# A change to a kernel

A Trainium2 kernel in raw Bass. Each change is traced through the code before it is run; then its result is given, and at the end why.

## The inputs

The reference program's inputs, by name, type and shape:

~~~text
L0_attn_x: float32 [8, 256, 128]
L0_attn_w_qkv: float32 [384, 128]
L0_attn_w_out: float32 [128, 128]
L0_ffn_w_gate_w: float32 [128, 8]
L0_ffn_w_gate_b: float32 [8]
L0_ffn_W1: float32 [8, 128, 32]
L0_ffn_b1: float32 [8, 32]
L0_ffn_W2: float32 [8, 32, 128]
L0_ffn_b2: float32 [8, 128]
L1_attn_w_kv_down: float32 [128, 128]
L1_attn_w_kv_up: float32 [128, 2048]
L1_attn_w_q: float32 [128, 1024]
L1_attn_w_out: float32 [1024, 128]
L1_ffn_w_in: float32 [512, 128]
L1_ffn_w_out: float32 [128, 256]
L1_ffn_w1: float32 [512, 128]
L1_ffn_w2: float32 [8, 128, 256]
L1_ffn_wg: float32 [2, 128]
L1_ffn_we: float32 [8, 128]
L1_ffn_gb: float32 [2]
L1_ffn_eb: float32 [8]
~~~

## The kernel

This version passes the check below. Parts that the changes do not touch are left out, as marked.

~~~python
from contextlib import ExitStack
import concourse.bass as bass
from concourse import mybir
F32 = mybir.dt.float32
F32R = mybir.dt.float32r
BF16 = mybir.dt.bfloat16
ALU = mybir.AluOpType
ACT = mybir.ActivationFunctionType
AX_X = mybir.AxisListType.X
B, S, D = 8, 256, 128
C = S // 128
NT = B * C
LH, LD = 16, 8
E = 8
SUB = 32
K_TOP = S // 2
NH, HD = 16, 64
NP = NH // 2
HID = 256
LN_EPS = 1e-5
EPS = 1e-6
KV = LH * (LD + 1) * LD
CUTS = dict(hid=1024, exp=2048, ffn=256)
CHUNK = sum(CUTS.values()) // NT
PARTS = (slice(0, 4), slice(4, NT))
NK = B * NP
UW = D + 1
RING = 4
EXPERT_BANKS = (4, 5, 7, 4)
GATE = (slice(0, C * (B - 2)), slice(C * (B - 2), NT))
GATE_STEP = NP * (B - 2) + 4
GATE_PARTS = (4, 6, 2, 5, 6, 7)
GATE_LINKS = sum(GATE_PARTS)
def build(nc, x_in, wqkv0, wout0, wgate0, bgate0, w1_0, b1_0, w2_0, b2_0, wcut, wgate1, bgate1, wdt_in, wraw_in,
          c_ident, c_identb, c_causal, c_maskneg, c_expand, c_rows, c_desc, out):
    with ExitStack() as ctx:
        def sb(name, shape, dt=F32):
            return ctx.enter_context(nc.sbuf_tensor(name, shape, dt))
        def sem(name):
            return ctx.enter_context(nc.semaphore(name))
        X = sb("X", [128, NT, D])
        wqkv = sb("wqkv", [128, 3 * D])
        wo0 = sb("wo0", [128, D])
        wg0 = sb("wg0", [128, E])
        bg0 = sb("bg0", [128, E])
        w1a = sb("w1a", [128, 2, 128])
        b1a = sb("b1a", [128, 2])
# ... lines 48 to 53 left out
            parts[name] = (whi[:, at:at + cols], wlo[:, at:at + cols])
            at += cols
        whic, wloc = (w[:, :].rearrange("p (k c) -> p k c", k=NT) for w in (whi, wlo))
        (wh_hi, wh_lo), (we_hi, we_lo), (wf_hi, wf_lo) = (parts[n] for n in ("hid", "exp", "ffn"))
        wdt = sb("wdt", [128, D])
        fold = sb("fold", [128, 1 + NP])
        A_hi, A_lo, N_hi, N_lo = (sb(n, [128, NH * D], F32R) for n in ("A_hi", "A_lo", "N_hi", "N_lo"))
        kvT = sb("kvT", [128, 2, NP, D])
        made32 = sb("made32", [128, 2, 4, D])
        wg1 = sb("wg1", [128, 10])
        bg1 = sb("bg1", [128, 10])
        ident = sb("ident", [128, 128])
        identb = sb("identb", [128, 128], BF16)
        causal = sb("causal", [128, 128])
        maskneg = sb("maskneg", [128, 128], BF16)
        ones = sb("ones", [128, 128])
        expand = sb("expand", [B * E, B, 2 * 128], BF16)
        rows = sb("rows", [B * E, B])
        desc = sb("desc", [128, E])
        stats = sb("stats", [128, NT, 6])
        mv = sb("mv", [128, NT, 2])
        veps = sb("veps", [128, NT])
        rstd = sb("rstd", [128, NT])
        neghalf = sb("neghalf", [128, NT])
        rstd3 = rstd[:, :, None]
        xn = sb("xn", [128, C, D])
        xn2 = sb("xn2", [128, C, D])
        xT = sb("xT", [128, S])
# ... lines 82 to 103 left out
        hs = early[:, 0:B * 2 * S].rearrange("p (b n t) -> p b n t", b=B, n=2)
        hm = mid[:, 0:4 * S].rearrange("p (r n t) -> p r n t", r=2, n=2)
        b2b = mid[:, 4 * S:4 * S + B * D].rearrange("p (b d) -> p b d", b=B)
        x2_hi, x2_lo = sb("x2_hi", [128, B, S], F32R), sb("x2_lo", [128, B, S], F32R)
        q_hi, q_lo = (sb(n, [128, RING, 2, S], F32R) for n in ("q_hi", "q_lo"))
        U = sb("U", [128, RING * C * 4 * UW])
        u129 = U[:, :].rearrange("p (r c h d) -> p r c h d", r=RING, c=C, h=4)
        wraw = U[:, 0:4 * NH * HD].rearrange("p (n a) -> p n a", n=4)
        wk_raw, wv_raw = wraw[:, 0, :], wraw[:, 1, :]
        wq_raw, wo_raw = (wraw[:, n, :].rearrange("p (k a) -> p k a", k=NP) for n in (2, 3))
        warm = sb("warm", [1, 1])
        pT = sb("pT", [128, 2, 3 * S])
        negm = sb("negm", [128, 2, C, 2, 32])
        rden = sb("rden", [128, 2, 2, C, 1])
        x3_hi, x3_lo = x2_hi, x2_lo
        prod = early[:, 0:2048].rearrange("p (c e d) -> p c e d", c=C, e=E)
        th = early[:, 2080:3104].rearrange("p (n t) -> p n t", n=4)
        hg = early[:, 3104:4128].rearrange("p (n t) -> p n t", n=4)
        hT_hi, hT_lo = (r[:, :, :, :].rearrange("p (n a) h t -> p n (a h) t", n=2) for r in (q_hi, q_lo))
        sums = mid[:, :].rearrange("p (c a) -> p c a", c=C)
        acc4 = sums[:, :, 0:512].rearrange("p c (e d) -> p c e d", e=4)
        acc2 = sums[:, :, 512:768].rearrange("p c (e d) -> p c e d", e=2)
        acc1 = sums[:, :, 768:896]
        PS = ctx.enter_context(nc.psum_tensor("PS", [128, 8, 512], F32))
        PSf = PS[:, :, :].rearrange("p k c -> p (k c)")
        Y = PS[:, 5:7, 0:C * UW].rearrange("p h (c d) -> p h c d", c=C)
# ... lines 130 to 154 left out
        def chain(eng, name, base=0):
            count = [0]
            def link(ins, start=None, apart=False):
                count[0] += 1
                ins.then_inc(s[name], 1)
                value = (0 if start is None else start) + base + count[0]
                if apart:
                    wait_apart(eng, (name, value))
                else:
                    eng.wait_ge(s[name], value)
            return link, count
        def pipeline(eng, stages, per, total, peel, tail, last):
            def steps(b, count=per):
                for p in range(count):
                    for lag, stage in stages:
                        k = per * b + (p - lag)
                        if isinstance(k, int) and not 0 <= k < total:
                            continue
                        stage(k, (p - lag) % per, b + (p - lag) // per)
# ... lines 174 to 181 left out
        def chunks(eng, stages):
            for p in range(NT + 6):
                for lag, stage in stages:
                    k = p - lag
                    if 0 <= k < NT:
                        stage(k, k % C, k // C)
        def sequences(eng, stages):
            pipeline(eng, stages, 2, B, 2, 0, 1)
        def short(eng, stages):
            pipeline(eng, stages, 2, B, 2, 0, 3)
        def from_(k, n):
            return not isinstance(k, int) or k >= n
        def a_steps(eng, stages, first=-2, last=NK + 12):
            for i in range(first, last):
                for stage in stages:
                    stage(i)
# ... lines 198 to 208 left out
        def upto(n, most):
            return min(n, most) if isinstance(n, int) else n
        def mm3(pe, dst, w, m, start=True, stop=True, skip=False):
            pe.matmul(dst, w[0], m[1], start=start, stop=False, skip_group_check=skip)
            pe.matmul(dst, w[1], m[0], start=False, stop=False, skip_group_check=skip)
            return pe.matmul(dst, w[0], m[0], start=False, stop=stop, skip_group_check=skip)
        @block.sync
        def _(sp):
            for n in range(4):
                sp.dma_start(X[:, 4 * n:4 * n + 4, :], x_in[:, 4 * n:4 * n + 4, :]).then_inc(s[f"ld_x{n}"], 16)
                if n == 0:
                    for dst, src in ((ident, c_ident), (wqkv, wqkv0)):
                        sp.dma_start(dst[:], src).then_inc(s["ld_w0"], 16)
            for dst, src in ((causal, c_causal), (wo0, wout0), (wg0, wgate0)):
                sp.dma_start(dst[:], src).then_inc(s["ld_w0"], 16)
            for n in range(2):
                sp.dma_start(wstage[:, n, :], wcut[:, n, :]).then_inc(s[f"ld_st{n}"], 16)
            for dst, src in ((bg0, bgate0), (w1a, w1_0), (b1a, b1_0), (w2a, w2_0), (b2a, b2_0),
                             (expand, c_expand), (rows, c_rows), (identb, c_identb), (maskneg, c_maskneg),
                             (desc, c_desc), (wg1, wgate1), (bg1, bgate1)):
                sp.dma_start(dst[:], src).then_inc(s["ld_w1"], 16)
            sp.dma_start(wdt[:], wdt_in).then_inc(s["ld_w2"], 16)
            for n in range(4):
                sp.dma_start(wraw[:, n, :], wraw_in[:, n, :]).then_inc(s["ld_w2"], 16)
            with sp.Fori(1, B) as b:
                for c in range(C):
                    sp.wait_ge(s["w_split"], C * b + (c - 1))
                    sp.dma_start(wstage[:, c, :], wcut[:, C * b + c, :]).then_inc(s[f"ld_st{c}"], 16)
            with sp.Fori(0, B) as b:
                sp.wait_ge(s["f_y"], b + 1)
                sp.dma_start(out[:, b, :, :], X[:, :, :].rearrange("p (b c) d -> p b c d", c=C)[:, b, :, :]).then_inc(s["out_done"], 16)
# ... lines 240 to 242 left out
        gateb = gate[:, :, :].rearrange("p (b c) e -> p b c e", c=C)
        def made_part(i):
            return i // 4, 4 * (i % 4 // 2), i % 2
        def made_tiles(i):
            of_n, p0, e = made_part(i)
            pair = ((A_hi, A_lo), (N_hi, N_lo))[of_n]
            return [w[:, :].rearrange("p (k e a) -> p k e a", k=NP, e=2)[:, p0:p0 + 4, e, :] for w in pair]
        @block.gpsimd
        def _(pool):
            pool.memset(v9[:, :, LD, :], 1.0)
            pool.memset(ones[:], 1.0).then_inc(s["ones"], 1)
            pool.memset(xn2[:, :, 0:1], 1.0)
            pool.memset(negm[:], 0.0)
            pool.memset(self32[:], 0.0)
            pool.memset(neghalf[:], -0.5).then_inc(s["nh"], 1)
            pool.wait_ge(s["nh"], 1)
            def root(stage, n, T=slice(0, C)):
                pool.wait_ge(s[stage + "_va"], n)
                pool.tensor_tensor(rstd[:, T], veps[:, T], neghalf[:, T], ALU.pow).then_inc(s[stage + "_rs"], 1)
            def key_values(k, c, b):
                if c == 0 and from_(k, 4):
                    pool.wait_ge(s["s1_pre"], k - 2)
                if c == 1 and from_(k, 2):
                    pool.wait_ge(s["s1_pre"], k - 1)
                pool.wait_ge(s["s1_vs"], k + 1)
# ... lines 268 to 273 left out
            def cut_low(k, c, b):
                pool.wait_ge(s["w_hi"], k + 1)
                pool.tensor_tensor(wloc[:, k, :], wstage[:, c, :], whic[:, k, :].bitcast(F32), ALU.subtract).then_inc(s["w_split"], 1)
            def fold_out(k, c, b):
# ... lines 278 to 283 left out
                pool.tensor_tensor(wdt[:], wdt[:], fold[:, 0:1].broadcast_to([128, D]), ALU.subtract)
                pool.tensor_tensor(wq_raw, wq_raw, fold[:, 1:, None].broadcast_to([128, NP, D]), ALU.subtract).then_inc(s["m_fold"], 1)
            for part in range(2):
                root("s1", 1 + part, PARTS[part])
            chunks(pool, ((2, key_values), (2, cut_low), (2, fold_out)))
            for part in range(2):
                root("s1", 3 + part, PARTS[part])
            def made_low(i):
                pool.wait_ge(s["m_32"], i + 1)
                pool.wait_ge(s["m_hi"], i + 1)
                hi, lo = made_tiles(i)
                pool.tensor_tensor(lo, made32[:, i % 2], hi.bitcast(F32), ALU.subtract).then_inc(s["m_lo"], 1)
            for i in range(6):
                made_low(i)
            pool.wait_ge(s["ld_w1"], 16 * 12)
            pool.wait_ge(s["s3_h"], B)
            pool.memset(b2b, 0.0).then_inc(s["s3_b2"], 1)
            pool.wait_ge(s["s3_b2"], 1)
            pool.tensor_tensor(b2b[0:B * E], b2a[:, None, :].broadcast_to([B * E, B, D]), rows[:, :, None].broadcast_to([B * E, B, D]),
                               ALU.mult).then_inc(s["s3_b2"], 1)
            for i in range(6, 8):
                made_low(i)
            pool.wait_ge(s["m_p"], 8)
            pool.memset(u129[:, :, :, :, D:D + 1], 1.0).then_inc(s["ones"], 1)
            root("s3", 1, slice(C, 2 * C))
            def causal_zeros(i):
                if not 0 <= i < NK:
# ... lines 311 to 317 left out
            def root3(i):
                if i % NP == 0 and 0 < i <= NK:
                    root("a3", i // NP)
                if i % NP == 2 and i // NP < B - 1:
                    root("s3", i // NP + 2, slice(C, 2 * C))
            a_steps(pool, (causal_zeros, root3))
            def add_experts(b):
                for c in range(C):
                    n = C * b + c
                    pool.wait_ge(s["f_pr"], 2 * n + 2)
                    pool.tensor_tensor(acc4[:, c], prod[:, c, 0:4, :], prod[:, c, 4:8, :], ALU.add).then_inc(s["f_ad"], 1)
                    pool.wait_ge(s["f_ad"], 2 * n + 1)
                    pool.tensor_tensor(acc2[:, c], acc4[:, c, 0:2, :], acc4[:, c, 2:4, :], ALU.add).then_inc(s["f_ad"], 1)
                    if c == 0 and b >= 1:
                        pool.wait_ge(s["f_y"], b)
                    pool.wait_ge(s["f_ad"], 2 * n + 2)
                    pool.tensor_tensor(acc1[:, c], acc2[:, c, 0, :], acc2[:, c, 1, :], ALU.add).then_inc(s["f_s1"], 1)
            for b in range(B):
                add_experts(b)
        @block.scalar
        def _(act):
            def turned_output(k, c, b):
                act.wait_ge(s["s1_oT"], k + 1)
                if from_(k, 2):
                    act.wait_ge(s["s1_pr"], k - 1)
                act.copy(oT[:, 128 * c:128 * c + 128], PS[:, 6, 128:256]).then_inc(s["s1_oTs"], 1)
            def turned_tokens(k, c, b):
                act.wait_ge(s["s1_xT"], k + 1)
                if from_(k, 2):
                    act.wait_ge(s["s1_qkv"], k - 1)
                act.copy(xT[:, 128 * c:128 * c + 128], PS[:, 6, 0:128]).then_inc(s["s1_xTs"], 1)
            def exponentials(k, c, b):
                act.wait_ge(s["s1_qkv"], k + 1)
                act.activation(neg[:], PS[:, 7, 0:2 * D], ACT.Relu, scale=-1.0).then_inc(s["s1_rel"], 1)
                if from_(k, 2):
                    act.wait_ge(s["s1_kv"], k - 1)
                act.copy(v9[:, c, 0:LD, :], PS[:, 7, 2 * D:3 * D].rearrange("p (h e) -> p e h", h=LH)).then_inc(s["s1_vs"], 1)
                if from_(k, 2):
                    act.wait_ge(s["s1_phi"], k - 1)
                act.wait_ge(s["s1_rel"], k + 1)
                act.activation(ex[:, c, :], neg[:], ACT.Exp, scale=-1.0).then_inc(s["s1_exp"], 1)
            def cut_high(k, c, b):
                act.wait_ge(s[f"ld_st{c}"], 16 * (b + 1))
                act.copy(whic[:, k, :], wstage[:, c, :]).then_inc(s["w_hi"], 1)
            act.wait_ge(s["ones"], 1)
            chunks(act, ((1, turned_tokens), (5, turned_output), (1, exponentials), (2, cut_high)))
            def turned1(b, par, _):
                act.wait_ge(s["s1_x1T"], b + 1)
                if from_(b, 2):
                    act.wait_ge(s["s1_lg"], b - 1)
                act.copy((xT, oT)[par][:], PS[:, par, 0:S]).then_inc(s["s1_x1s"], 1)
                act.copy(x1T[:, b, :], PS[:, par, 0:S]).then_inc(s["s1_x1s"], 1)
            def logits1(b, par, _):
                act.wait_ge(s["s1_lg"], b + 1)
                act.copy(gateb[:, b, :, :], PS[:, 2 + par, 0:C * E].rearrange("p (c e) -> p c e", c=C)).then_inc(s["s1_lgs"], 1)
            sequences(act, ((0, turned1), (1, logits1)))
            act.wait_ge(s["s2_d"], 1)
            act.activation(gb_[:], ga[:], ACT.Exp).then_inc(s["s2_e"], 1)
            act.wait_ge(s["ld_w1"], 16 * 12)
            def gelu(b):
                act.wait_ge(s["s3_h"], b + 1)
                for half in range(2):
                    last = act.activation(hs[:, b, half, :], PS[:, 4 + b % 2, S * half:S * half + S], ACT.Gelu, bias=b1a[:, half:half + 1])
                last.then_inc(s["s3_g"], 1)
            def keys_values(i):
                act.wait_ge(s["m_kv"], i + 1)
                act.activation(kvT[:, i // 2, 4 * (i % 2):4 * (i % 2) + 4, :], PS[:, 6 + i % 2, :].rearrange("p (k a) -> p k a", k=4),
                               ACT.Copy, scale=1.0 if i // 2 else float(HD) ** -0.5).then_inc(s["m_kvs"], 1)
            def made_high(i):
                act.wait_ge(s["m_p"], i + 1)
                if i >= 2:
                    act.wait_ge(s["m_lo"], i - 1)
                ps = PS[:, 6 + i % 2, :].rearrange("p (k a) -> p k a", k=4)
                act.copy(made32[:, i % 2], ps).then_inc(s["m_32"], 1)
                act.copy(made_tiles(i)[0], ps).then_inc(s["m_hi"], 1)
            keys_values(0)
            keys_values(1)
# ... lines 395 to 404 left out
            act.activation(warm[:], ones[0:1, 0:1], ACT.Exp)
            def high_tokens(b, bank):
                act.wait_ge(s["s3_xT"], b + 1)
                act.copy(x2_hi[:, b, :], PS[:, bank, 0:S]).then_inc(s["s3_hi"], 1)
            high_tokens(0, 3)
            act.wait_ge(s["ones"], 2)
            def high_queries(i):
                k = i + 2
                if not 0 <= k < NK:
                    return
                act.wait_ge(s["a_q"], k + 1)
                if k >= RING:
                    act.wait_ge(s["a_st"], k - RING + 1)
                act.copy(q_hi[:, k % RING], PS[:, 0, :].rearrange("p (h t) -> p h t", h=2)).then_inc(s["a_qh"], 1)
            def exps(i):
                if not 0 <= i < NK:
                    return
                act.wait_ge(s["a_st"], i + 1)
                if i >= 2:
                    act.wait_ge(s["a_y"], i - 1)
                act.activation(pT[:, i % 2, :], PSf[:, 3 * 512:3 * 512 + 3 * S], ACT.Exp).then_inc(s["a_exp"], 1)
            def maxima(i):
                k = i + 1
                if not 0 <= k < NK:
                    return
                act.wait_ge(s["a_mT"], k + 1)
                act.wait_ge(s["a_ql"], k + 1)
                for c in range(C):
                    for h in range(2):
                        row = 32 * (2 * c + h)
                        last = act.copy(q_hi[0:1, k % RING, h, 128 * c:128 * c + 128], PS[row:row + 1, 1, 0:128])
                last.then_inc(s["a_mc"], 1)
            def keep_values(i):
                g = i + 2
                if not 0 <= g < NK:
                    return
                act.wait_ge(s["a_u"], g + 1)
                if g // 2 >= RING:
                    act.wait_ge(s["a_y"], 2 * (g // 2 - RING) + 2)
                act.copy(u129[:, g // 2 % RING, g % 2, :, 0:D], PS[:, 7, :].rearrange("p (h d) -> p h d", h=4)).then_inc(s["a_us"], 1)
            def turned3(b):
                act.wait_ge(s["a3_xT"], b + 1)
                if b >= 1:
                    act.wait_ge(s["a3_lg"], b)
                act.copy(xT[:], PS[:, 7, 0:S]).then_inc(s["a3_xs"], 1)
                act.copy(x3_hi[:, b, :], PS[:, 7, 0:S]).then_inc(s["a3_hi"], 1)
            def logits3(b):
                act.wait_ge(s["a3_lg"], b + 1)
                lg = PS[:, 7, 0:C * 10].rearrange("p (c e) -> p c e", c=C)
                act.copy(gateb[:, b, :, :], lg[:, :, 2:10])
                act.copy(gcb[:, b, :, 0:2], lg[:, :, 0:2]).then_inc(s["a3_lgs"], 1)
            def slot(i):
                work, b = next_slot(i)
                if work == "turn":
                    high_tokens(b, 7)
                if work == "turn3":
                    turned3(b)
                if work == "logits3":
                    logits3(b)
            def gate_exp(n, i):
                act.wait_ge(s["s5g_d"], 2 * n + i + 1)
                act.activation((gb_, gd)[i][:, GATE[n], :], ga[:, GATE[n], :], ACT.Exp).then_inc(s["s5g_e"], 1)
            def tanh(b, par):
                act.wait_ge(s["f_ha"], b + 1)
                if from_(b, 1):
                    act.wait_ge(s["f_g"], b)
                act.activation(th, PS[:, 0:2, :].rearrange("p n (m t) -> p (n m) t", m=2), ACT.Tanh, scale=0.5).then_inc(s["f_th"], 1)
            def hidden_high(b, par):
                act.wait_ge(s["f_g"], b + 1)
                if from_(b, 2):
                    act.wait_ge(s["f_sh"], b - 1)
                act.copy(hT_hi[:, par], hg).then_inc(s["f_ghi"], 1)
            def gates(i):
                if i == GATE_STEP + 1:
                    gate_exp(0, 0)
                if i == GATE_STEP + 4:
                    gate_exp(0, 1)
            def beginning(i):
                if i == NK - 1:
                    tanh(0, 0)
# ... lines 485 to 497 left out
        def _(v):
            def statistics(k):
                return v.bn_stats(stats[:, k, :], X[:, k, :])
            def moments_all(n):
                for part, T in enumerate(PARTS):
# ... lines 503 to 512 left out
                    v.wait_ge(s["s1_vec"], 2 * part + 2 if n == 1 else 5 + part)
                    v.tensor_scalar(veps[:, T], mv[:, T, 1], LN_EPS, None, ALU.add).then_inc(s["s1_va"], 1)
            def moments(b, link, start, stage, at=0):
                for c in range(C):
                    last = v.bn_stats(stats[:, at + c, :], Xb[:, b, c, :])
                link(last, start, apart=True)
                for c in range(C):
                    last = v.bn_aggr(mv[:, at + c, :], stats[:, at + c, :])
                link(last, start)
                v.tensor_scalar(veps[:, at:at + C], mv[:, at:at + C, 1], LN_EPS, None, ALU.add).then_inc(s[stage + "_va"], 1)
            def normalised(b, stage, n, dst=xn, first=0, at=0):
                v.wait_ge(s[stage + "_rs"], n)
                for c in range(C):
                    last = v.tensor_scalar(dst[:, c, first:], Xb[:, b, c, first:], mv[:, at + c, 0:1], rstd[:, at + c:at + c + 1],
                                           ALU.subtract, ALU.mult)
                return last
            moments_all(1)
            def apply1(k, c, b):
                if isinstance(k, int) and k in (0, PARTS[1].start):
                    v.wait_ge(s["s1_rs"], 1 + k // PARTS[1].start)
                if from_(k, 2):
                    v.wait_ge(s["s1_xT"], k - 1)
                v.tensor_scalar(xn[:, c, :], X[:, k, :], mv[:, k, 0:1], rstd3[:, k, :],
                                ALU.subtract, ALU.mult).then_inc(s["s1_xn"], 1)
            def features(k, c, b):
                if from_(k, 2):
                    v.wait_ge(s["s1_kv"], k - 1)
                    v.wait_ge(s["s1_mul"], k - 1)
                v.wait_ge(s["s1_exp"], k + 1)
                v.scalar_tensor_tensor(out=qk[:, c, :], in0=PS[:, 7, 0:2 * D], scalar=0.0,
                                       in1=ex[:, c, :], op0=ALU.max, op1=ALU.add).then_inc(s["s1_phi"], 1)
            def times_queries(k, c, b):
                v.wait_ge(s["s1_pre"], k + 1)
                v.tensor_tensor(mul.rearrange("p (g e a) -> p g e a", g=3, e=3),
                                PS[:, 3 * c:3 * c + 3, 0:3 * D].rearrange("p g (e a) -> p g e a", e=3),
                                qk[:, c, 0:D][:, None, None, :].broadcast_to([128, 3, 3, D]), ALU.mult).then_inc(s["s1_mul"], 1)
            def sums(k, c, b):
                v.wait_ge(s["s1_mul"], k + 1)
                v.tensor_reduce(den0[:], mul[:, D * LD:].rearrange("p (n d) -> p n d", d=LD), AX_X, ALU.add).then_inc(s["s1_den"], 1)
                v.tensor_reduce(PS[:, 3 * c, 3 * D:4 * D], mul[:, 0:D * LD].rearrange("p (n d) -> p n d", d=LD), AX_X,
                                ALU.add).then_inc(s["s1_num"], 1)
            def guard(k, c, b):
                v.wait_ge(s["s1_den"], 3 * k + 1)
                v.tensor_scalar(den0[:], den0[:], EPS, None, ALU.max).then_inc(s["s1_den"], 1)
            def attention(k, c, b):
                v.wait_ge(s["s1_den"], 3 * k + 2)
# ... lines 559 to 563 left out
                v.tensor_tensor(o0[:, c, :].rearrange("p (h e) -> p e h", h=LH),
                                PS[:, 3 * c, 3 * D:4 * D].rearrange("p (e h) -> p e h", e=LD),
                                den0[:][:, None, :].broadcast_to([128, LD, LH]), ALU.mult).then_inc(s["s1_o"], 1)
            def residual1(k, c, b):
                v.wait_ge(s["s1_pr"], k + 1)
                v.tensor_tensor(X[:, k, :], X[:, k, :], PS[:, 6, 2 * D:3 * D], ALU.add).then_inc(s["s1_res"], 1)
            def statistics1(k, c, b):
                v.wait_ge(s["s1_res"], k + 1)
                statistics(k).then_inc(s["s1_stat"], 1)
# ... lines 573 to 576 left out
                if isinstance(b, int) and C * b in (0, PARTS[1].start):
                    v.wait_ge(s["s1_rs"], 3 + C * b // PARTS[1].start)
                if from_(b, 2):
                    v.wait_ge(s["s1_x1T"], b - 1)
                for c in range(C):
                    k = C * b + c
                    last = v.tensor_scalar((xn, o0)[par][:, c, :], X[:, k, :], mv[:, k, 0:1], rstd3[:, k, :],
                                           ALU.subtract, ALU.mult)
                last.then_inc(s["s1_xn1"], 1)
            sequences(v, ((0, apply1b),))
            link, _ = chain(v, "s2_vec")
            v.wait_ge(s["s1_lgs"], B)
            v.wait_ge(s["ld_w1"], 16 * 12)
            wideE = [128, NT, E]
            def over(t):
                return t[:].broadcast_to(wideE)
            descb = desc[:, None, :].broadcast_to(wideE)
            def first_max(link, vals, onehot, scratch):
                link(v.tensor_reduce(gm[:], vals, AX_X, ALU.max))
                link(v.tensor_tensor(scratch, vals, over(gm), ALU.is_equal))
                link(v.tensor_tensor(scratch, scratch, descb, ALU.mult))
                link(v.tensor_reduce(gs[:], scratch, AX_X, ALU.max))
                link(v.tensor_tensor(onehot, scratch, over(gs), ALU.is_equal))
            link(v.tensor_tensor(gate[:], gate[:], bg0[:, None, :].broadcast_to(wideE), ALU.add))
            link(v.tensor_reduce(gm[:], gate[:], AX_X, ALU.max))
# ... lines 602 to 624 left out
            v.tensor_scalar(self32[0:B * E], rank[(K_TOP // 8) % 2][:], 0.0, None, ALU.is_lt).then_inc(s["s2_sel"], 1)
            def choose(b, bank):
                v.wait_ge(s["s3_g"], b + 1)
                if b >= 2:
                    v.wait_ge(s["s3_o"], b - 1)
                v.wait_ge(s["s3_m"], b + 1)
                v.tensor_tensor(hm[:, b % 2], PS[:, bank, :].rearrange("p (n t) -> p n t", n=2), hs[:, b], ALU.mult).then_inc(s["s3_hm"], 1)
            def residual_s3(b, bank):
                v.wait_ge(s["s3_o"], b + 1)
                v.tensor_tensor(Xb[:, b, :, :], Xb[:, b, :, :], PS[:, bank, 0:S].rearrange("p (c d) -> p c d", c=C), ALU.add).then_inc(s["s3_res"], 1)
            def moments_s3(b):
                v.wait_ge(s["s3_res"], b + 1)
                link, count = chain(v, "s3_vec")
                moments(b, link, b * 2, "s3", C)
            def apply_s3(b):
                if b >= 1:
                    v.wait_ge(s["s3_xT"], b)
                normalised(b, "s3", b + 1, xn2, 1, C).then_inc(s["s3_xn"], 1)
            def low_tokens(b, bank):
                v.wait_ge(s["s3_hi"], b + 1)
                v.tensor_tensor(x2_lo[:, b, :], PS[:, bank, 0:S], x2_hi[:, b, :].bitcast(F32), ALU.subtract).then_inc(s["s3_lo"], 1)
            choose(0, 0)
            residual_s3(0, 2)
# ... lines 648 to 650 left out
            def low_queries(i):
                k = i + 2
                if not 0 <= k < NK:
                    return
                v.wait_ge(s["a_qh"], k + 1)
                v.tensor_tensor(q_lo[:, k % RING], PS[:, 0, :].rearrange("p (h t) -> p h t", h=2), q_hi[:, k % RING].bitcast(F32),
                                ALU.subtract).then_inc(s["a_ql"], 1)
            def row_max(i):
                k = i + 1
                if not 0 <= k < NK:
                    return
                v.wait_ge(s["a_s"], k + 1)
                if k >= 2:
                    v.wait_ge(s["a_mT"], k - 1)
                v.tensor_reduce(negm[:, k % 2, 1, :, 0], PS[:, 1, :].rearrange("p (h t) -> p h t", h=2), AX_X, ALU.max, negate=True)
                v.tensor_reduce(negm[:, k % 2, 0, :, 0], PS[:, 2, 0:S].rearrange("p (h t) -> p h t", h=2), AX_X, ALU.max,
                                negate=True).then_inc(s["a_max"], 1)
            def add_heads(i):
                k = i - 1
                if not 0 <= k < NK:
                    return
                b = k // NP
                v.wait_ge(s["a_y"], k + 1)
                v.reciprocal(rden[:, k % 2], Y[:, :, :, D:UW]).then_inc(s["a_rec"], 1)
                v.wait_ge(s["a_rec"], k + 1)
                if k >= 1:
                    v.wait_ge(s["a_yn"], k)
                for h in range(2):
                    for c in range(C):
                        last = v.scalar_tensor_tensor(out=Xb[:, b, c, :], in0=Y[:, h, c, 0:D], scalar=rden[:, k % 2, h, c, :],
                                                      in1=Xb[:, b, c, :], op0=ALU.mult, op1=ALU.add)
                    if h == 0:
                        last.then_inc(s["a_half"], 1)
                        v.wait_ge(s["a_half"], k + 1)
                last.then_inc(s["a_yn"], 1)
            def moments3(b):
                link, count = chain(v, "a3_vec")
                v.wait_ge(s["a_yn"], NP * (b + 1))
                moments(b, link, b * 2, "a3")
            def apply3(b):
                if b >= 1:
                    v.wait_ge(s["a3_xT"], b)
                normalised(b, "a3", b + 1).then_inc(s["a3_xn"], 1)
            def low3(b):
                v.wait_ge(s["a3_hi"], b + 1)
                v.tensor_tensor(x3_lo[:, b, :], PS[:, 7, 0:S], x3_hi[:, b, :].bitcast(F32), ALU.subtract).then_inc(s["a3_lo"], 1)
# ... lines 697 to 717 left out
            def hidden(b, par):
                v.wait_ge(s["f_th"], b + 1)
                v.scalar_tensor_tensor(out=th, in0=th, scalar=1.0, in1=a_ps, op0=ALU.add, op1=ALU.mult).then_inc(s["f_th2"], 1)
            def hidden_gated(b, par):
                v.wait_ge(s["f_hb"], b + 1)
                if from_(b, 1):
                    v.wait_ge(s["f_ghi"], b)
                v.wait_ge(s["f_th2"], b + 1)
                v.scalar_tensor_tensor(out=hg, in0=th, scalar=0.5, in1=b_ps, op0=ALU.mult, op1=ALU.mult).then_inc(s["f_g"], 1)
            def hidden_low(b, par):
                v.wait_ge(s["f_ghi"], b + 1)
                v.tensor_tensor(hT_lo[:, par], hg, hT_hi[:, par].bitcast(F32), ALU.subtract).then_inc(s["f_glo"], 1)
            def gate_part(n, part):
                T = GATE[n]
# ... lines 732 to 736 left out
                def over(a, *shape):
                    return a.broadcast_to([128, nt, *shape])
                def first_max(vals, onehot):
                    link(v.tensor_reduce(top, vals, AX_X, ALU.max))
                    link(v.tensor_tensor(less, vals, over(top, E), ALU.is_equal))
                    link(v.tensor_tensor(less, less, over(desc[:, None, :], E), ALU.mult))
                    link(v.tensor_reduce(total, less, AX_X, ALU.max))
                    link(v.tensor_tensor(onehot, less, over(total, E), ALU.is_equal))
# ... lines 745 to 778 left out
            def gates(i):
                if i == GATE_STEP:
                    v.wait_ge(s["a3_lgs"], B - 2)
                for part, step in enumerate((0, 2, 3, 5, 6, 7)):
                    if i == GATE_STEP + step:
                        gate_part(0, part)
# ... lines 785 to 790 left out
            def weigh(b, c, n):
                k = 4 * b + 2 * c + n
                if n == 0 and from_(b, 1):
                    v.wait_ge(s["f_ad"], 2 * (C * (b - 1) + c) + 2)
                v.wait_ge(s["f_ex"], k + 1)
                v.tensor_tensor(prod[:, c, 4 * n:4 * n + 4, :], PS[:, EXPERT_BANKS[2 * c + n], :].rearrange("p (m d) -> p m d", m=4),
                                gateb[:, b, c, 4 * n:4 * n + 4][:, :, None].broadcast_to([128, 4, D]), ALU.mult).then_inc(s["f_pr"], 1)
            def final(b):
                v.wait_ge(s["f_s1"], C * b + C)
                v.wait_ge(s["f_sh"], b + 1)
                v.tensor_tensor(Xb[:, b, :, :], Xb[:, b, :, :], PS[:, 6, 0:S].rearrange("p (c d) -> p c d", c=C), ALU.add).then_inc(s["f_r1"], 1)
                v.wait_ge(s["f_r1"], b + 1)
                v.tensor_tensor(Xb[:, b, :, :], Xb[:, b, :, :], acc1, ALU.add).then_inc(s["f_y"], 1)
            for b in range(B):
                if b == 1:
# ... lines 806 to 826 left out
        def _(pe):
            def transposes(bank, src, sem_name):
                for c in range(C):
                    last = pe.transpose(PS[:, bank, 128 * c:128 * c + 128], src[:, c, :], ident[:])
                last.then_inc(s[sem_name], 1)
# ... lines 832 to 840 left out
            def turn_tokens(k, c, b):
                pe.wait_ge(s["s1_xn"], k + 1)
                if k >= 1:
                    pe.wait_ge(s["s1_xTs"], k)
                if k >= 5:
                    pe.wait_ge(s["s1_oTs"], k - 4)
                    pe.wait_ge(s["s1_res"], k - 4)
                pe.transpose(PS[:, 6, 0:128], xn[:, c, :], ident[:]).then_inc(s["s1_xT"], 1)
            def project1(k, c, b):
                pe.wait_ge(s["s1_xTs"], k + 1)
                if k >= 1:
                    pe.wait_ge(s["s1_phi"], k)
                pe.matmul(PS[:, 7, 0:3 * D], xT[:, 128 * c:128 * c + 128], wqkv[:], start=True, stop=True).then_inc(s["s1_qkv"], 1)
            def project_output(k, c, b):
                pe.wait_ge(s["s1_oTs"], k + 1)
                if k + 4 < NT:
                    pe.wait_ge(s["s1_xTs"], k + 5)
                pe.matmul(PS[:, 6, 2 * D:3 * D], oT[:, 128 * c:128 * c + 128], wo0[:], start=True, stop=True).then_inc(s["s1_pr"], 1)
            def states(k, c, b):
                pe.wait_ge(s["s1_kv"], k + 1)
# ... lines 861 to 869 left out
            def carry(k, c, b):
                if c == 1:
                    pe.wait_ge(s["s1_kv"], k)
                    if k >= 2:
                        pe.wait_ge(s["s1_o"], k - 1)
                    for g in range(3):
                        pe.matmul(PS[:, 3 * c + g, 0:3 * D], ones[:], kv[:, b % 2, 3 * D * g:3 * D * g + 3 * D],
                                  start=True, stop=False, skip_group_check=True)
# ... lines 878 to 880 left out
            def turn1(b, par, _):
                pe.wait_ge(s["s1_xn1"], b + 1)
                if from_(b, 2):
                    pe.wait_ge(s["s1_x1s"], 2 * b - 2)
                for c in range(C):
                    last = pe.transpose(PS[:, par, 128 * c:128 * c + 128], (xn, o0)[par][:, c, :], ident[:])
                last.then_inc(s["s1_x1T"], 1)
            def logits1(b, par, _):
                pe.wait_ge(s["s1_x1s"], 2 * b + 1)
                if from_(b, 2):
                    pe.wait_ge(s["s1_lgs"], b - 1)
                for c in range(C):
                    last = pe.matmul(PS[:, 2 + par, E * c:E * c + E], (xT, oT)[par][:, 128 * c:128 * c + 128], wg0[:], start=True, stop=True)
                last.then_inc(s["s1_lg"], 1)
            sequences(pe, ((0, turn1), (1, logits1)))
            def hidden0(b):
                if b >= 2:
                    pe.wait_ge(s["s3_g"], b - 1)
                for half in range(2):
                    last = pe.matmul(PS[:, 4 + b % 2, S * half:S * half + S], w1a[:, half, :], x1T[:, b, :], start=True, stop=True)
                last.then_inc(s["s3_h"], 1)
            def keys_values(i):
                if i >= 2:
                    pe.wait_ge(s["m_hi"], i - 1)
                w = (wk_raw, wv_raw)[i // 2]
                for t in range(4):
                    o = 128 * (4 * (i % 2) + t)
                    last = pe.matmul(PS[:, 6 + i % 2, 128 * t:128 * t + 128], w[:, o:o + 128], wdt[:], start=True, stop=True)
                last.then_inc(s["m_kv"], 1)
            def multiplied(i):
                pe.wait_ge(s["m_kvs"], 2 if i < 2 else 4)
                if i >= 2:
                    pe.wait_ge(s["m_hi"], i - 1)
                of_n, p0, e = made_part(i)
                h = slice(HD * e, HD * e + HD)
                for t in range(4):
                    w, m = (kvT[h, 1, p0 + t, :], wo_raw[h, p0 + t, :]) if of_n else (wq_raw[h, p0 + t, :], kvT[h, 0, p0 + t, :])
                    last = pe.matmul(PS[:, 6 + e, 128 * t:128 * t + 128], w, m, start=True, stop=True)
                last.then_inc(s["m_p"], 1)
            pe.wait_ge(s["ld_w1"], 16 * 12)
            pe.wait_ge(s["ld_w2"], 16 * 5)
            pe.wait_ge(s["m_fold"], 2)
            pe.wait_ge(s["s1_oTs"], NT)
            pe.wait_ge(s["s1_res"], NT)
            keys_values(0)
            keys_values(1)
            hidden0(0)
            hidden0(1)
            multiplied(0)
            multiplied(1)
            pe.wait_ge(s["s2_rt"], 1)
            for c in range(C):
# ... lines 933 to 941 left out
            pe.wait_ge(s["s2_sel"], 1)
            def spread(b, bank):
                for half in range(2):
                    last = pe.matmul(PS[:, bank, S * half:S * half + S], expand[:, b, 128 * half:128 * half + 128], selb[:], start=True, stop=True)
                last.then_inc(s["s3_m"], 1)
            def outputs0(b, bank):
                pe.wait_ge(s["s3_hm"], b + 1)
                for c in range(C):
                    t = slice(128 * c, 128 * c + 128)
                    for half in range(2):
                        pe.matmul(PS[:, bank, t], hm[:, b % 2, half, t], w2a[:, half, :], start=(half == 0), stop=False)
                    last = pe.matmul(PS[:, bank, t], self32[:, t], b2b[:, b, :], start=False, stop=True)
                last.then_inc(s["s3_o"], 1)
            def turn_s3(b, bank):
                pe.wait_ge(s["s3_xn"], b + 1)
                transposes(bank, xn2, "s3_xT")
# ... lines 958 to 975 left out
                last.then_inc(s["a_q"], 1)
            def scores(i):
                k = i + 1
                if not 0 <= k < NK:
                    return
                b, r = k // NP, k % RING
                pe.wait_ge(s["a_qh"], k + 1)
                if k >= 1:
                    pe.wait_ge(s["a_mc"], k)
                for bank, c in ((1, 1), (2, 0)):
                    keys = 128 * (c + 1)
                    for h in range(2):
                        pe.matmul(PS[:, bank, keys * h:keys * h + keys], q_hi[:, r, h, 128 * c:128 * c + 128], x2_hi[:, b, 0:keys],
                                  start=(h == 0), stop=False, skip_group_check=True)
                    last = pe.matmul(PS[:, bank, 0:2 * keys].rearrange("p (h t) -> p h t", h=2)[:, :, 128 * c:128 * c + 128], identb[:],
                                     maskneg[:, None, :].broadcast_to([128, 2, 128]), start=False, stop=True, skip_group_check=True)
                last.then_inc(s["a_s"], 1)
            def turn_max(i):
                k = i + 1
                if not 0 <= k < NK:
                    return
                pe.wait_ge(s["a_max"], k + 1)
                four = negm[:, k % 2].rearrange("p c h n -> p (c h n)")[:, 0:97]
                pe.transpose(PS[0:97, 1, 0:128], four, ident[:]).then_inc(s["a_mT"], 1)
            def scores_t(i):
                if not 0 <= i < NK:
                    return
                b, r = i // NP, i % RING
                pe.wait_ge(s["a_mc"], i + 1)
                pe.wait_ge(s["a_ql"], i + 1)
                if i >= 1:
                    pe.wait_ge(s["a_exp"], i)
                for c in range(C):
                    t = slice(128 * c, 128 * c + 128)
                    dst = PS[:, 3 + c, 0:2 * (S - 128 * c)].rearrange("p (h t) -> p h t", h=2)
                    last = mm3(pe, dst, (x2_hi[:, b, t], x2_lo[:, b, t]), (q_hi[:, r, :, 128 * c:S], q_lo[:, r, :, 128 * c:S]))
                last.then_inc(s["a_st"], 1)
# ... lines 1013 to 1028 left out
            def values(i):
# ... lines 1030 to 1039 left out
                t, w = slice(128 * c, 128 * c + 128), slice(512 * j, 512 * j + 512)
                mm3(pe, PS[:, 7, :], (x2_hi[:, b, t], x2_lo[:, b, t]), (N_hi[:, w], N_lo[:, w])).then_inc(s["a_u"], 1)
            def turn3(b):
                pe.wait_ge(s["a3_xn"], b + 1)
                transposes(7, xn, "a3_xT")
            def logits3(b):
                pe.wait_ge(s["a3_xs"], b + 1)
                pe.wait_ge(s["a3_hi"], b + 1)
                pe.wait_ge(s["a3_lo"], b + 1)
                for c in range(C):
                    last = pe.matmul(PS[:, 7, 10 * c:10 * c + 10], xT[:, 128 * c:128 * c + 128], wg1[:], start=True, stop=True)
                last.then_inc(s["a3_lg"], 1)
# ... lines 1052 to 1078 left out
            def beginning(i):
                if i == NK - 1:
                    for name in ("a_ql", "a_mc", "a_max"):
                        pe.wait_ge(s[name], NK)
                    hidden(0, (0, 1))
# ... lines 1084 to 1113 left out
                last.then_inc(s["f_sh"], 1)
            for b in range(B):
                outputs(b, b % 2)
                if b == 1:
                    pe.wait_ge(s["f_pr"], 4 * b + 3)
                    logits3(B - 1)
                if b + 2 < B:
                    hidden(b + 2, range(4))
                if b == 0:
                    pe.wait_ge(s["f_pr"], 4 * b + 3)
                    turn3(B - 1)
_INS = ["x", "wqkv0", "wout0", "wgate0", "bgate0", "w1_0", "b1_0", "w2_0", "b2_0", "wcut", "wgate1", "bgate1", "wdt", "wraw",
        "c_ident", "c_identb", "c_causal", "c_maskneg", "c_expand", "c_rows", "c_desc"]
def kernel(**inputs):
    import ml_dtypes
    import numpy as np
    import concourse.bacc as _bacc
    from concourse.bass_utils import run_bass_kernel_spmd as _run
    i = {k: np.asarray(a) for k, a in inputs.items()}
    HDIM = NH * HD
    p = np.arange(128)
    j = np.arange(128)
    a = {
        "x": i["L0_attn_x"].reshape(NT, 128, D).transpose(1, 0, 2),
        "wqkv0": i["L0_attn_w_qkv"].T, "wout0": i["L0_attn_w_out"].T,
        "wgate0": i["L0_ffn_w_gate_w"], "bgate0": np.broadcast_to(i["L0_ffn_w_gate_b"], (128, E)),
        "w1_0": i["L0_ffn_W1"].reshape(2, 4, D, SUB).transpose(2, 0, 1, 3).reshape(128, 2, 128),
        "b1_0": i["L0_ffn_b1"].reshape(2, 128).T,
        "w2_0": i["L0_ffn_W2"].reshape(2, 128, D).transpose(1, 0, 2),
        "b2_0": np.broadcast_to(i["L0_ffn_b2"], (B, E, D)).reshape(B * E, D),
        "wcut": np.concatenate([
            i["L1_ffn_w_in"].T, i["L1_ffn_w1"].T,
            i["L1_ffn_w2"].transpose(2, 0, 1).reshape(2, 128, E, D).transpose(1, 0, 2, 3).reshape(128, 2 * E * D),
            i["L1_ffn_w_out"].T.reshape(2, 128, D).transpose(1, 0, 2).reshape(128, 2 * D)], axis=1).reshape(128, NT, CHUNK),
        "wdt": i["L1_attn_w_kv_down"].T,
        "wraw": np.stack([
            i["L1_attn_w_kv_up"][:, :HDIM], i["L1_attn_w_kv_up"][:, HDIM:],
            i["L1_attn_w_q"].T.reshape(NP, 128, D).transpose(1, 0, 2).reshape(128, NP * D),
            i["L1_attn_w_out"].reshape(NP, 128, D).transpose(1, 0, 2).reshape(128, NP * D)], axis=1),
        "wgate1": np.concatenate([i["L1_ffn_wg"], i["L1_ffn_we"]]).T,
        "bgate1": np.broadcast_to(np.concatenate([i["L1_ffn_gb"], i["L1_ffn_eb"]]), (128, 10)),
        "c_ident": np.eye(128, dtype=np.float32),
        "c_identb": np.eye(128, dtype=ml_dtypes.bfloat16),
        "c_causal": (j[None, :] >= p[:, None]).astype(np.float32),
        "c_maskneg": np.where(j[None, :] > p[:, None], -1e30, 0.0).astype(ml_dtypes.bfloat16),
        "c_expand": np.array([[[r == E * b + h // SUB for h in range(E * SUB)] for b in range(B)] for r in range(B * E)]).astype(ml_dtypes.bfloat16),
        "c_rows": (np.arange(B * E)[:, None] // E == np.arange(B)).astype(np.float32),
        "c_desc": np.broadcast_to(np.arange(E, 0, -1, dtype=np.float32), (128, E)),
    }
    nc = _bacc.Bacc("TRN2", target_bir_lowering=False, num_devices=1)
    arrays, args = {}, []
    for name in _INS:
        arr = np.ascontiguousarray(a[name])
        arrays[f"in_{name}"] = arr
        args.append(nc.dram_tensor(f"in_{name}", arr.shape, mybir.dt.from_np(arr.dtype), kind="ExternalInput").ap())
    args.append(nc.dram_tensor("out_0", (128, B, C, D), F32, kind="ExternalOutput").ap())
    build(nc, *args)
    r = _run(nc, [arrays], core_ids=[0])
    return r.results[0]["out_0"].transpose(1, 2, 0, 3).reshape(B, S, D)
~~~

## The check

Each version is built for the chip and then run in the instruction-level simulator with its race detector on. The run must end, and the outputs must be finite and agree with the reference within bounds. A version can fail by a data race, a semaphore race, a deadlock, NaN or inf, wrong values, a read of memory that it has not written, or a refusal by the build. The simulator fills memory that was never written with NaN and refuses most reads of bytes that still belong to an earlier tile.

## Change 1, to the kernel above

~~~diff
--- before.py
+++ after.py
@@ -32,7 +32,7 @@
 GATE_PARTS = (4, 6, 2, 5, 6, 7)
 GATE_LINKS = sum(GATE_PARTS)
 def build(nc, x_in, wqkv0, wout0, wgate0, bgate0, w1_0, b1_0, w2_0, b2_0, wcut, wgate1, bgate1, wdt_in, wraw_in,
-          c_ident, c_identb, c_causal, c_maskneg, c_expand, c_rows, c_desc, out):
+          c_ident, c_causal, c_maskneg, c_expand, c_rows, c_desc, out):
     with ExitStack() as ctx:
         def sb(name, shape, dt=F32):
             return ctx.enter_context(nc.sbuf_tensor(name, shape, dt))
@@ -63,9 +63,9 @@
         wg1 = sb("wg1", [128, 10])
         bg1 = sb("bg1", [128, 10])
         ident = sb("ident", [128, 128])
-        identb = sb("identb", [128, 128], BF16)
         causal = sb("causal", [128, 128])
         maskneg = sb("maskneg", [128, 128], BF16)
+        mask = sb("mask", [128, S])
         ones = sb("ones", [128, 128])
         expand = sb("expand", [B * E, B, 2 * 128], BF16)
         rows = sb("rows", [B * E, B])
@@ -113,7 +113,7 @@
         wq_raw, wo_raw = (wraw[:, n, :].rearrange("p (k a) -> p k a", k=NP) for n in (2, 3))
         warm = sb("warm", [1, 1])
         pT = sb("pT", [128, 2, 3 * S])
-        negm = sb("negm", [128, 2, C, 2, 32])
+        topm = sb("topm", [128, 2, C, 2, 32])
         rden = sb("rden", [128, 2, 2, C, 1])
         x3_hi, x3_lo = x2_hi, x2_lo
         prod = early[:, 0:2048].rearrange("p (c e d) -> p c e d", c=C, e=E)
@@ -224,7 +224,7 @@
             for n in range(2):
                 sp.dma_start(wstage[:, n, :], wcut[:, n, :]).then_inc(s[f"ld_st{n}"], 16)
             for dst, src in ((bg0, bgate0), (w1a, w1_0), (b1a, b1_0), (w2a, w2_0), (b2a, b2_0),
-                             (expand, c_expand), (rows, c_rows), (identb, c_identb), (maskneg, c_maskneg),
+                             (expand, c_expand), (rows, c_rows), (maskneg, c_maskneg),
                              (desc, c_desc), (wg1, wgate1), (bg1, bgate1)):
                 sp.dma_start(dst[:], src).then_inc(s["ld_w1"], 16)
             sp.dma_start(wdt[:], wdt_in).then_inc(s["ld_w2"], 16)
@@ -252,7 +252,8 @@
             pool.memset(v9[:, :, LD, :], 1.0)
             pool.memset(ones[:], 1.0).then_inc(s["ones"], 1)
             pool.memset(xn2[:, :, 0:1], 1.0)
-            pool.memset(negm[:], 0.0)
+            pool.memset(mask[:, 0:128], 0.0)
+            pool.memset(topm[:], 0.0)
             pool.memset(self32[:], 0.0)
             pool.memset(neghalf[:], -0.5).then_inc(s["nh"], 1)
             pool.wait_ge(s["nh"], 1)
@@ -295,7 +296,7 @@
                 pool.tensor_tensor(lo, made32[:, i % 2], hi.bitcast(F32), ALU.subtract).then_inc(s["m_lo"], 1)
             for i in range(6):
                 made_low(i)
-            pool.wait_ge(s["ld_w1"], 16 * 12)
+            pool.wait_ge(s["ld_w1"], 16 * 11)
             pool.wait_ge(s["s3_h"], B)
             pool.memset(b2b, 0.0).then_inc(s["s3_b2"], 1)
             pool.wait_ge(s["s3_b2"], 1)
@@ -373,7 +374,7 @@
             sequences(act, ((0, turned1), (1, logits1)))
             act.wait_ge(s["s2_d"], 1)
             act.activation(gb_[:], ga[:], ACT.Exp).then_inc(s["s2_e"], 1)
-            act.wait_ge(s["ld_w1"], 16 * 12)
+            act.wait_ge(s["ld_w1"], 16 * 11)
             def gelu(b):
                 act.wait_ge(s["s3_h"], b + 1)
                 for half in range(2):
@@ -432,7 +433,7 @@
                 for c in range(C):
                     for h in range(2):
                         row = 32 * (2 * c + h)
-                        last = act.copy(q_hi[0:1, k % RING, h, 128 * c:128 * c + 128], PS[row:row + 1, 1, 0:128])
+                        last = act.activation(q_hi[0:1, k % RING, h, 128 * c:128 * c + 128], PS[row:row + 1, 1, 0:128], ACT.Copy, scale=-1.0)
                 last.then_inc(s["a_mc"], 1)
             def keep_values(i):
                 g = i + 2
@@ -586,7 +587,8 @@
             sequences(v, ((0, apply1b),))
             link, _ = chain(v, "s2_vec")
             v.wait_ge(s["s1_lgs"], B)
-            v.wait_ge(s["ld_w1"], 16 * 12)
+            v.wait_ge(s["ld_w1"], 16 * 11)
+            link(v.tensor_copy(mask[:, 128:S], maskneg[:]))
             wideE = [128, NT, E]
             def over(t):
                 return t[:].broadcast_to(wideE)
@@ -662,9 +664,13 @@
                 v.wait_ge(s["a_s"], k + 1)
                 if k >= 2:
                     v.wait_ge(s["a_mT"], k - 1)
-                v.tensor_reduce(negm[:, k % 2, 1, :, 0], PS[:, 1, :].rearrange("p (h t) -> p h t", h=2), AX_X, ALU.max, negate=True)
-                v.tensor_reduce(negm[:, k % 2, 0, :, 0], PS[:, 2, 0:S].rearrange("p (h t) -> p h t", h=2), AX_X, ALU.max,
-                                negate=True).then_inc(s["a_max"], 1)
+                for bank, c in ((1, 1), (2, 0)):
+                    keys = 128 * (c + 1)
+                    for h in range(2):
+                        sc = PS[:, bank, keys * h:keys * h + keys]
+                        last = v.tensor_tensor_reduce(out=sc, in0=sc, in1=mask[:, S - keys:S],
+                                                      scale=1.0, scalar=-3.0e38, op0=ALU.add, op1=ALU.max, accum_out=topm[:, k % 2, c, h, 0:1])
+                last.then_inc(s["a_max"], 1)
             def add_heads(i):
                 k = i - 1
                 if not 0 <= k < NK:
@@ -917,7 +923,7 @@
                     w, m = (kvT[h, 1, p0 + t, :], wo_raw[h, p0 + t, :]) if of_n else (wq_raw[h, p0 + t, :], kvT[h, 0, p0 + t, :])
                     last = pe.matmul(PS[:, 6 + e, 128 * t:128 * t + 128], w, m, start=True, stop=True)
                 last.then_inc(s["m_p"], 1)
-            pe.wait_ge(s["ld_w1"], 16 * 12)
+            pe.wait_ge(s["ld_w1"], 16 * 11)
             pe.wait_ge(s["ld_w2"], 16 * 5)
             pe.wait_ge(s["m_fold"], 2)
             pe.wait_ge(s["s1_oTs"], NT)
@@ -985,17 +991,15 @@
                 for bank, c in ((1, 1), (2, 0)):
                     keys = 128 * (c + 1)
                     for h in range(2):
-                        pe.matmul(PS[:, bank, keys * h:keys * h + keys], q_hi[:, r, h, 128 * c:128 * c + 128], x2_hi[:, b, 0:keys],
-                                  start=(h == 0), stop=False, skip_group_check=True)
-                    last = pe.matmul(PS[:, bank, 0:2 * keys].rearrange("p (h t) -> p h t", h=2)[:, :, 128 * c:128 * c + 128], identb[:],
-                                     maskneg[:, None, :].broadcast_to([128, 2, 128]), start=False, stop=True, skip_group_check=True)
+                        last = pe.matmul(PS[:, bank, keys * h:keys * h + keys], q_hi[:, r, h, 128 * c:128 * c + 128], x2_hi[:, b, 0:keys],
+                                         start=True, stop=True)
                 last.then_inc(s["a_s"], 1)
             def turn_max(i):
                 k = i + 1
                 if not 0 <= k < NK:
                     return
                 pe.wait_ge(s["a_max"], k + 1)
-                four = negm[:, k % 2].rearrange("p c h n -> p (c h n)")[:, 0:97]
+                four = topm[:, k % 2].rearrange("p c h n -> p (c h n)")[:, 0:97]
                 pe.transpose(PS[0:97, 1, 0:128], four, ident[:]).then_inc(s["a_mT"], 1)
             def scores_t(i):
                 if not 0 <= i < NK:
@@ -1123,7 +1127,7 @@
                     pe.wait_ge(s["f_pr"], 4 * b + 3)
                     turn3(B - 1)
 _INS = ["x", "wqkv0", "wout0", "wgate0", "bgate0", "w1_0", "b1_0", "w2_0", "b2_0", "wcut", "wgate1", "bgate1", "wdt", "wraw",
-        "c_ident", "c_identb", "c_causal", "c_maskneg", "c_expand", "c_rows", "c_desc"]
+        "c_ident", "c_causal", "c_maskneg", "c_expand", "c_rows", "c_desc"]
 def kernel(**inputs):
     import ml_dtypes
     import numpy as np
@@ -1153,7 +1157,6 @@
         "wgate1": np.concatenate([i["L1_ffn_wg"], i["L1_ffn_we"]]).T,
         "bgate1": np.broadcast_to(np.concatenate([i["L1_ffn_gb"], i["L1_ffn_eb"]]), (128, 10)),
         "c_ident": np.eye(128, dtype=np.float32),
-        "c_identb": np.eye(128, dtype=ml_dtypes.bfloat16),
         "c_causal": (j[None, :] >= p[:, None]).astype(np.float32),
         "c_maskneg": np.where(j[None, :] > p[:, None], -1e30, 0.0).astype(ml_dtypes.bfloat16),
         "c_expand": np.array([[[r == E * b + h // SUB for h in range(E * SUB)] for b in range(B)] for r in range(B * E)]).astype(ml_dtypes.bfloat16),
~~~

### Trace

1. Hunks in order.
   - `build` signature, `_INS` and the `a` dict: `c_identb` goes out of all three.
   - SBUF: `identb` (256 B per partition) goes; `mask` [128, 256] F32 (1024 B) comes; `negm` becomes `topm`, same shape.
   - SP: the `identb` load leaves the `ld_w1` list.
   - Pool: `mask[:, 0:128]` and `topm` are set to 0.
   - Pool, ACT, DVE, PE: `ld_w1` waits go from 16*12 to 16*11.
   - ACT `maxima`: plain copy becomes Copy with `scale=-1.0`, bank 1 to `q_hi` row 0.
   - DVE, after `s1_lgs`: a linked copy `maskneg` to `mask[:, 128:S]` on `s2_vec`.
   - DVE `row_max`: two negated reduces become four `tensor_tensor_reduce`, in place in banks 1 and 2, maxima to `topm`.
   - PE `scores`: the mask matmul goes, each head gets `start=True, stop=True`. `turn_max` reads `topm`.

2. Arguments. The signature runs `c_ident, c_causal, c_maskneg, c_expand, c_rows, c_desc, out`. `_INS` ends `c_ident, c_causal, c_maskneg, c_expand, c_rows, c_desc`, and `out_0` is appended. The positions agree, and `a` is indexed by `_INS` names.

3. `ld_w1` count. The list is now bg0, w1a, b1a, w2a, b2a, expand, rows, maskneg, desc, wg1, bg1: 11 loads, 176 in all. The four changed waits ask 176, the full count, so every load has landed; the Trainium skill's page "DMA: Bandwidth & Descriptors" warns that an intermediate value does not tell which bytes have landed, and 176 is not intermediate. Whether a left-out line also waits on `ld_w1` is not visible.

4. Space. Growth is 1024 − 256 = 768 B per partition. Several allocations are in left-out lines, so the total cannot be formed.

5. Who writes `mask` before its first read?
   Columns 128:256 come from DVE itself, after `v.wait_ge(s["ld_w1"], 16 * 11)`; the `link` then waits on `s2_vec`, so the copy is complete before later DVE work. BF16 to F32 on copy is a cast DVE performs, and the −1e30 rounded to BF16 stays large and finite.
   Columns 0:128 come from Pool. Its queue then runs memsets of `topm`, `self32` and `neghalf` with `nh`, waits `nh >= 1`, and runs `root("s1", ...)`, which increments `s1_rs`. DVE waits `s1_rs` in `apply1`.
   Does `nh` cover the earlier memset? The skill's page on the GPSIMD engine says one Pool instruction is no barrier between Q7 cores, but each core takes its instructions in order, and completion needs all eight cores. The completion of `neghalf` therefore follows every core's share of `mask`. Closed by `pool.wait_ge(s["nh"], 1)` followed by the `s1_rs` increment.

6. The added link on `s2_vec`. It is the first link, count 1; each later link's value is `base + count[0]`, so values shift by one together. Could an absolute wait elsewhere go wrong? The printed waits around it use `s2_d`, `s2_rt`, `s2_sel`; lines 602 to 624 are left out. No printed line depends on the old value.

7. Slices in `row_max`. For (1, 1), keys = 256: head 0 uses bank 1 columns 0:256, head 1 256:512, with `mask[:, 0:256]`, zeros then triangle; query block 1 against key blocks 0 and 1 needs just that. For (2, 0), keys = 128: columns 0:128 and 128:256, with `mask[:, 128:256]`, the triangle alone. In the old matmul, `identb` times `maskneg` placed the same [query, key] triangle in the last 128 columns of each head. The orientation agrees: `maskneg` has p as query and −1e30 for j > p.

8. Operands. `in0` is PSUM, `in1` is SBUF: one PSUM tensor input, as the PSUM page asks. `out` is F32 to PSUM, 4 bytes. Only one tensor is in SBUF, so the quadrant hang has no first instruction here. The output equals `in0` element for element, so no shifted overlap arises, and a PSUM operand excludes the two-port split. The initial −3.0e38 is below any masked score; column 0 is never masked, so each maximum is a real score. No overflow: −1e30 plus a score is about −1e30.

9. Matmul flags. Head 0 in bank 1 opens and closes its group; head 1's start clears the bits of the whole bank, not the data. Does anything accumulate on head 0 afterwards? The mask matmul that did so is gone. Both heads' 512 columns (256 in bank 2) are written before `a_s`. The dropped `skip_group_check` meets no open group in these calls.

10. Synchronisation, banks 1 and 2 now being written by DVE. k = 0 (i = −1): PE writes both banks, `a_s` reaches 1; DVE waits 1, does four instructions, the last raises `a_max` to 1. PE `turn_max` waits `a_max >= 1` and then overwrites bank 1 columns 0:128. The first three DVE instructions carry no increment; DVE is strict FIFO by the skill, and the fourth completes after them in one pipeline. ACT waits `a_mT >= 1`, reads rows 0, 32, 64, 96, and raises `a_mc`.
    k = 1: `scores` waits `a_mc >= 1`, which follows `a_mT`, which follows `a_max`, so bank 2's DVE write is also over. A middle trip, k = 30, waits `a_mc >= 30` in the same chain.
    Last, k = 63: `beginning` waits `a_mc` and `a_max` at NK = 64 before reusing banks 0 and 1.
    No new engine overlaps on banks 1 or 2 in the printed lines.

11. `topm`. At k it is half `k % 2`; from k = 2 DVE waits `a_mT >= k - 1`, so transpose k − 2 has read its half. Positions (c, h, 0) are flat offsets 0, 32, 64, 96, inside 0:97; the other columns are zero from Pool, written under the name `topm` and ordered as in step 5. Are the accumulator outputs settled when PE reads? They belong to their instructions, and `a_max` rides the fourth.

12. Sign. The reduces formerly used `negate=True`; the copy now has `scale=-1.0`. Exactly one negation stays. Input is PSUM F32, output `q_hi` F32R, a single partition each, starting at 32-multiples; `keys_values` has the same ACT form with an immediate scale. `a_ql >= k + 1` still protects `q_lo` from seeing the altered row 0. `scores_t` waits `a_mc >= i + 1` and `a_ql`.

13. Remaining names. No printed use of `identb` or `negm` survives; PE's other transposes use `ident`. `maskneg` is read only by the new copy.

14. Weighing. No fault follows from the printed lines. The riskiest new access is the in-place DVE write of bank 1 ahead of PE's transpose into the same columns; `pe.wait_ge(s["a_max"], k + 1)` closes it. Residual doubt rests on the left-out lines (a further `ld_w1` wait, an absolute `s2_vec` value, the SBUF total) and on the builder's acceptance of the reduce form, on which the Trainium skill does not say. The forecast is a pass.

Verdict before the run: it passes the check (chance of passing: 77 in 100).

### Result

The version passed the check.

## Why change 1 passed

A near version failed with a data race:

~~~text
RaceCondition: Single-core race (core 0)
WRITE(masked) without proper synchronization with prior op WRITE(masked) which is DVE instruction #301, but this WRITE is only synchronized with DVE instructions through #299.
Prior Instruction I-2718 : DVE TENSOR_TENSOR_REDUCE_ADD_MAX wait:S[a_s]>=1 out=[dt.float32@masked_set:[[256, 128], [1, 256]], dt.float32@topm_set+64:[[256, 128], [1, 1]]] in=[dt.float32@PS_set+512:[[4096, 128], [1, 256]], dt.float32@mask_set:[[256, 128], [1, 256]], -300000000000000000000000000000000000000, 1] isa_opcode=174 verify=True op_name=TENSOR_TENSOR_REDUCE_ADD_MAX rd1_en=True subdim=0 shape=CustomDveShape.TTSS imm2=0.0 row=1 perf_max=0 stateful=False 
[cut]
~~~

From that version to this one:

~~~diff
--- before.py
+++ after.py
@@ -67,5 +67,4 @@
         maskneg = sb("maskneg", [128, 128], BF16)
         mask = sb("mask", [128, S])
-        masked = sb("masked", [128, S])
         ones = sb("ones", [128, 128])
         expand = sb("expand", [B * E, B, 2 * 128], BF16)
@@ -669,5 +668,6 @@
                     keys = 128 * (c + 1)
                     for h in range(2):
-                        last = v.tensor_tensor_reduce(out=masked[:, 0:keys], in0=PS[:, bank, keys * h:keys * h + keys], in1=mask[:, S - keys:S],
+                        sc = PS[:, bank, keys * h:keys * h + keys]
+                        last = v.tensor_tensor_reduce(out=sc, in0=sc, in1=mask[:, S - keys:S],
                                                       scale=1.0, scalar=-3.0e38, op0=ALU.add, op1=ALU.max, accum_out=topm[:, k % 2, c, h, 0:1])
                 last.then_inc(s["a_max"], 1)
~~~

The place that could most easily have broken is `row_max`. It issues four `tensor_tensor_reduce` in a row on DVE with no wait between them, and each writes a full `out` besides its maximum.

The line that keeps it right is `sc = PS[:, bank, keys * h:keys * h + keys]`, used as both `out` and `in0`. The four outputs are bank 1 columns 0:256 and 256:512, and bank 2 columns 0:128 and 128:256. They are disjoint, as are the `topm` offsets 64, 96, 0 and 32. No reduce writes what another writes.

In the near version all four wrote `masked[:, 0:keys]`. The message gives the earlier write: DVE #301, reading `PS_set+512` (bank 1, head 0) and putting its maximum at `topm_set+64`. The later write to `masked` is synchronised with DVE only through #299. That later one is likely the head 1 reduce.

The rule comes from the message: two DVE writes to the same bytes need a wait or an explicit drain between them, and program order does not count.

Between trips, `scores` waits `a_mc`, which follows `a_mT` and `a_max`, before PE rewrites the banks.

The trace in hindsight. The pass was reached partly: step 7 lists the four column ranges that decide the case, but no step asks whether the four unwaited writes overlap. Step 14 names the in-place DVE write of bank 1 ahead of PE's transpose as the riskiest access instead; `a_max` does close it.

Step 10's "the fourth completes after them in one pipeline" goes beyond the strict FIFO queue that the skill page states. The simulator accepted the single increment, which settles nothing about the chip.

Recounted and right: 11 loads and 176, 768 B of growth, NK = 64.

The result settles, for build and simulator, the doubts over left-out lines in steps 3, 4 and 6 and over the reduce form in step 14.

To carry over. When a DVE reduction is replaced by a form that also writes a full elementwise output, compare the output ranges of consecutive unwaited instructions: a shared scratch buffer races, disjoint ranges that none of the other instructions reads do not.
